# Attention phase, full-attention layer: the low-part split between two engines, the step of the row-maximum transpose, and the result additions spread over two steps

A Trainium2 kernel in raw Bass, reviewed for correctness before it was run.

## The reference

~~~python
import numpy as np
import jax
import jax.numpy as jnp
def _softmax(x, axis=-1):
    return jax.nn.softmax(x, axis=axis)
def _gelu(x):
    return jax.nn.gelu(x, approximate=True)
def _silu(x):
    return jax.nn.silu(x)
def _sigmoid(x):
    return jax.nn.sigmoid(x)
def _layernorm(x, axis=-1, eps=1e-05):
    m = jnp.mean(x, axis=axis, keepdims=True)
    v = jnp.var(x, axis=axis, keepdims=True)
    return (x - m) / jnp.sqrt(v + eps)
def _scatter_add(tgt, idx, src, axis=0):
    return tgt.at[idx].add(src)
def _segment_sum(src, seg, n):
    return jax.ops.segment_sum(src, seg, n)
kernel_name = 'mk_conv_preact_d2_conv_nhwc768_r2_c73782'
def setup_inputs(seed: int=0):
    np.random.seed(seed)
    _w = jnp.asarray
    def _rec_inputs():
        import jax
        import jax.numpy as jnp
        _gk = jax.random.key(seed)
        x = -0.0005058 + 1 * jax.random.normal(jax.random.fold_in(_gk, 1), (2, 48, 48, 384), jnp.float32)
        return x
    x = _rec_inputs()
    def _L0_conv_setup():
        import jax, jax.numpy as jnp
        import numpy as np
        D_MODEL = 384
        D_HEAD = 32
        N_HEADS = D_MODEL // D_HEAD
        KERNEL = 7
        NEG_INF = -1e+30
        def make_neighbourhood_mask(kernel_h, kernel_w, canvas_h, canvas_w):
            h_ramp = jnp.arange(canvas_h)
            w_ramp = jnp.arange(canvas_w)
            h_pos, w_pos = jnp.meshgrid(h_ramp, w_ramp, indexing='ij')
            start_h = jnp.clip(h_pos - kernel_h // 2, 0, canvas_h - kernel_h)[..., None, None]
            end_h = start_h + kernel_h
            start_w = jnp.clip(w_pos - kernel_w // 2, 0, canvas_w - kernel_w)[..., None, None]
            end_w = start_w + kernel_w
            h_range = h_ramp.reshape(1, 1, canvas_h, 1)
            w_range = w_ramp.reshape(1, 1, 1, canvas_w)
            mask = (h_range >= start_h) & (h_range < end_h) & (w_range >= start_w) & (w_range < end_w)
            return mask.reshape(canvas_h * canvas_w, canvas_h * canvas_w)
        key = jax.random.key(seed)
        k1, k2, k3, k4, k5, k6 = jax.random.split(key, 6)
        x = jax.random.normal(k1, (2, 48, 48, D_MODEL), dtype=jnp.float32)
        registers = jax.random.normal(k2, (16, D_MODEL), dtype=jnp.float32)
        scale = 1.0 / np.sqrt(D_MODEL)
        qkv_w = jax.random.normal(k3, (3 * D_MODEL, D_MODEL), dtype=jnp.float32) * scale
        qkv_b = jax.random.normal(k4, (3 * D_MODEL,), dtype=jnp.float32) * 0.01
        out_w = jax.random.normal(k5, (D_MODEL, D_MODEL), dtype=jnp.float32) * scale
        out_b = jax.random.normal(k6, (D_MODEL,), dtype=jnp.float32) * 0.01
        return {'x': x, 'registers': registers, 'qkv_w': qkv_w, 'qkv_b': qkv_b, 'out_w': out_w, 'out_b': out_b}
    _L0_conv_all = _L0_conv_setup()
    _L0_conv_in = {k: v for k, v in _L0_conv_all.items() if k in ('registers', 'qkv_w', 'qkv_b', 'out_w', 'out_b')}
    del _L0_conv_all
    def _L1_conv_setup():
        import jax, jax.numpy as jnp
        import numpy as np
        NUM_HEADS = 12
        def _rel_pos_table(rel_pos, size):
            coords = jnp.arange(size)[:, None] - jnp.arange(size)[None, :] + (size - 1)
            return rel_pos[coords]
        key = jax.random.key(seed)
        ks = jax.random.split(key, 7)
        B, H, W, C = (8, 32, 32, 384)
        hd = C // NUM_HEADS
        return {'x': jax.random.normal(ks[0], (B, H, W, C), jnp.float32), 'qkv_w': jax.random.normal(ks[1], (3 * C, C), jnp.float32) * 0.02, 'qkv_b': jax.random.normal(ks[2], (3 * C,), jnp.float32) * 0.02, 'proj_w': jax.random.normal(ks[3], (C, C), jnp.float32) * 0.02, 'proj_b': jax.random.normal(ks[4], (C,), jnp.float32) * 0.02, 'rel_pos_h': jax.random.normal(ks[5], (2 * H - 1, hd), jnp.float32) * 0.02, 'rel_pos_w': jax.random.normal(ks[6], (2 * W - 1, hd), jnp.float32) * 0.02}
    _L1_conv_all = _L1_conv_setup()
    _L1_conv_in = {k: v for k, v in _L1_conv_all.items() if k in ('qkv_w', 'qkv_b', 'proj_w', 'proj_b', 'rel_pos_h', 'rel_pos_w')}
    del _L1_conv_all
    return {'x': x, 'L0_conv_registers': _L0_conv_in['registers'], 'L0_conv_qkv_w': _L0_conv_in['qkv_w'], 'L0_conv_qkv_b': _L0_conv_in['qkv_b'], 'L0_conv_out_w': _L0_conv_in['out_w'], 'L0_conv_out_b': _L0_conv_in['out_b'], 'L1_conv_qkv_w': _L1_conv_in['qkv_w'], 'L1_conv_qkv_b': _L1_conv_in['qkv_b'], 'L1_conv_proj_w': _L1_conv_in['proj_w'], 'L1_conv_proj_b': _L1_conv_in['proj_b'], 'L1_conv_rel_pos_h': _L1_conv_in['rel_pos_h'], 'L1_conv_rel_pos_w': _L1_conv_in['rel_pos_w']}
def reference(x, L0_conv_registers, L0_conv_qkv_w, L0_conv_qkv_b, L0_conv_out_w, L0_conv_out_b, L1_conv_qkv_w, L1_conv_qkv_b, L1_conv_proj_w, L1_conv_proj_b, L1_conv_rel_pos_h, L1_conv_rel_pos_w):
    import jax
    import jax.numpy as jnp
    def _L0_conv_ref(x, registers, qkv_w, qkv_b, out_w, out_b):
        import jax, jax.numpy as jnp
        import numpy as np
        D_MODEL = 384
        D_HEAD = 32
        N_HEADS = D_MODEL // D_HEAD
        KERNEL = 7
        NEG_INF = -1e+30
        def make_neighbourhood_mask(kernel_h, kernel_w, canvas_h, canvas_w):
            h_ramp = jnp.arange(canvas_h)
            w_ramp = jnp.arange(canvas_w)
            h_pos, w_pos = jnp.meshgrid(h_ramp, w_ramp, indexing='ij')
            start_h = jnp.clip(h_pos - kernel_h // 2, 0, canvas_h - kernel_h)[..., None, None]
            end_h = start_h + kernel_h
            start_w = jnp.clip(w_pos - kernel_w // 2, 0, canvas_w - kernel_w)[..., None, None]
            end_w = start_w + kernel_w
            h_range = h_ramp.reshape(1, 1, canvas_h, 1)
            w_range = w_ramp.reshape(1, 1, 1, canvas_w)
            mask = (h_range >= start_h) & (h_range < end_h) & (w_range >= start_w) & (w_range < end_w)
            return mask.reshape(canvas_h * canvas_w, canvas_h * canvas_w)
        n, h, w, _ = x.shape
        nh, e = (N_HEADS, D_HEAD)
        s = h * w
        r = registers.shape[0]
        qkv = x @ qkv_w.T + qkv_b
        qkv = qkv.reshape(n, h, w, 3, nh, e)
        qkv = qkv.transpose(3, 0, 4, 1, 2, 5).reshape(3, n, nh, s, e)
        q, k, v = (qkv[0], qkv[1], qkv[2])
        reg_kv = registers @ qkv_w[D_MODEL:].T + qkv_b[D_MODEL:]
        reg_kv = reg_kv.reshape(r, 2, nh, e).transpose(1, 2, 0, 3)
        reg_k = jnp.broadcast_to(reg_kv[0][None], (n, nh, r, e))
        reg_v = jnp.broadcast_to(reg_kv[1][None], (n, nh, r, e))
        k_cat = jnp.concatenate([k, reg_k], axis=-2)
        v_cat = jnp.concatenate([v, reg_v], axis=-2)
        mask = make_neighbourhood_mask(KERNEL, KERNEL, h, w)
        mask_cat = jnp.concatenate([mask, jnp.ones((s, r), dtype=bool)], axis=-1)
        scale = 1.0 / jnp.sqrt(jnp.asarray(e, dtype=x.dtype))
        scores = jnp.einsum('bnqe,bnke->bnqk', q, k_cat) * scale
        scores = jnp.where(mask_cat[None, None], scores, NEG_INF)
        attn = jax.nn.softmax(scores, axis=-1)
        o = jnp.einsum('bnqk,bnke->bnqe', attn, v_cat)
        o = o.transpose(0, 2, 1, 3).reshape(n, h, w, nh * e)
        return o @ out_w.T + out_b
    def _L1_conv_ref(x, qkv_w, qkv_b, proj_w, proj_b, rel_pos_h, rel_pos_w):
        import jax, jax.numpy as jnp
        import numpy as np
        NUM_HEADS = 12
        def _rel_pos_table(rel_pos, size):
            coords = jnp.arange(size)[:, None] - jnp.arange(size)[None, :] + (size - 1)
            return rel_pos[coords]
        B, H, W, C = x.shape
        nh = NUM_HEADS
        hd = C // nh
        scale = hd ** (-0.5)
        N = H * W
        qkv = jnp.einsum('bhwc,oc->bhwo', x, qkv_w) + qkv_b
        qkv = qkv.reshape(B, N, 3, nh, hd).transpose(2, 0, 3, 1, 4)
        qkv = qkv.reshape(3, B * nh, N, hd)
        q, k, v = (qkv[0], qkv[1], qkv[2])
        q = q * scale
        attn = jnp.einsum('bqd,bkd->bqk', q, k)
        Rh = _rel_pos_table(rel_pos_h, H)
        Rw = _rel_pos_table(rel_pos_w, W)
        r_q = q.reshape(B * nh, H, W, hd)
        rel_h = jnp.einsum('bhwc,hkc->bhwk', r_q, Rh)
        rel_w = jnp.einsum('bhwc,wkc->bhwk', r_q, Rw)
        attn = (attn.reshape(B * nh, H, W, H, W) + rel_h[:, :, :, :, None] + rel_w[:, :, :, None, :]).reshape(B * nh, N, N)
        attn = jax.nn.softmax(attn, axis=-1)
        out = jnp.einsum('bqk,bkd->bqd', attn, v)
        out = out.reshape(B, nh, H, W, hd).transpose(0, 2, 3, 1, 4).reshape(B, H, W, C)
        out = jnp.einsum('bhwc,oc->bhwo', out, proj_w) + proj_b
        return out
    def _gn(v, G=32, eps=1e-05):
        B_, H_, W_, C_ = v.shape
        g = v.reshape(B_, H_, W_, G, C_ // G)
        m = jnp.mean(g, axis=(1, 2, 4), keepdims=True)
        s = jnp.var(g, axis=(1, 2, 4), keepdims=True)
        return ((g - m) / jnp.sqrt(s + eps)).reshape(v.shape)
    def _ln_c(v, eps=1e-06):
        m = jnp.mean(v, axis=-1, keepdims=True)
        s = jnp.var(v, axis=-1, keepdims=True)
        return (v - m) / jnp.sqrt(s + eps)
    def _ln_t(v, eps=1e-05):
        m = jnp.mean(v, axis=-1, keepdims=True)
        s = jnp.var(v, axis=-1, keepdims=True)
        return (v - m) / jnp.sqrt(s + eps)
    def _to_tokens(v):
        B_, H_, W_, C_ = v.shape
        return v.reshape(B_, H_ * W_, C_)
    def _from_tokens(t, like):
        return t.reshape(like.shape)
    x = x + _L0_conv_ref(_gn(x), L0_conv_registers, L0_conv_qkv_w, L0_conv_qkv_b, L0_conv_out_w, L0_conv_out_b)
    x = x + _L1_conv_ref(_gn(x), L1_conv_qkv_w, L1_conv_qkv_b, L1_conv_proj_w, L1_conv_proj_b, L1_conv_rel_pos_h, L1_conv_rel_pos_w)
    return x
_drawn_inputs = setup_inputs
def setup_inputs(seed=0):
    import zlib
    import numpy as np
    out = dict(_drawn_inputs(seed))
    spreads = {}
    factors = {'L0_conv_qkv_b': 6.238,
     'L0_conv_out_b': 5.218,
     'L1_conv_qkv_w': 4.283,
     'L1_conv_qkv_b': 7.631,
     'L1_conv_proj_w': 3.289,
     'L1_conv_proj_b': 2.91,
     'L1_conv_rel_pos_h': 8.0,
     'L1_conv_rel_pos_w': 8.0}
    for name, (base, spread) in spreads.items():
        noise = np.random.default_rng([zlib.crc32(name.encode()), seed]).standard_normal(out[name].shape)
        drawn = base * np.exp(spread * noise) if base else spread * noise
        out[name] = jnp.asarray(drawn.astype(out[name].dtype))
    for name, factor in factors.items():
        out[name] = (out[name] * factor).astype(out[name].dtype)
    return out
~~~

## The kernel before

This version passed the check below.

Parts that the change does not touch are left out, as marked.

~~~python
from contextlib import ExitStack
import numpy as np
import concourse.bass as bass
from concourse import mybir
F32 = mybir.dt.float32
F16 = mybir.dt.float16
BF16 = mybir.dt.bfloat16
ACT = mybir.ActivationFunctionType
ALU = mybir.AluOpType
AX = mybir.AxisListType
B, SIDE, C = 2, 48, 384
TOK = SIDE * SIDE
ALL = B * TOK
HEADS, D = 12, 32
REGS, WINDOW = 16, 7
CT = C // 128
GROUPS = 32
HPT = 128 // D
EPS = 1e-5
W_SCALE = 64.0
INV_SCALE = 4096.0
Q_SCALE = float(D) ** -0.5
KR, KC = 8, 16
NA, NS = SIDE // KR, SIDE // KC
TILES = NA * NS
STRIP = SIDE * KC
UNIT = KR * SIDE
PIECE = 384
PIECES = TOK // PIECE
QT = UNIT // 128
HALO = WINDOW // 2
VW = 2 * D + 1
BIG = 32768.0
STAGES = HEADS * B
B_ROWS = 2 * SIDE + 1
M_ROW = 2 * SIDE
def due(count):
    return not isinstance(count, int) or count > 0
def each_stage(engine, stage):
    for b in range(B):
# ... lines 41 to 46 left out
def window_of(tile, size, limit):
    return max(0, tile * size - HALO), min(limit, (tile + 1) * size + HALO)
def rects(a):
    out = []
# ... lines 51 to 102 left out
def norm_and_project(nc, ctx, x, values, layer, dram, sem):
    w_hi = ctx.enter_context(nc.sbuf_tensor(f"w_hi{layer}", [128, CT, 3 * C], F16))
    w_lo = ctx.enter_context(nc.sbuf_tensor(f"w_lo{layer}", [128, CT, 3 * C], F16))
# ... lines 106 to 108 left out
def group_norm(nc, ctx, x, w_hi, w_lo, layer, dram, sem):
    w = ctx.enter_context(nc.sbuf_tensor(f"w{layer}", [128, CT, 3 * C], F32))
    regs = ctx.enter_context(nc.sbuf_tensor(f"regs{layer}", [128, CT * REGS], F32))
    normed = ctx.enter_context(nc.sbuf_tensor(f"gn_out{layer}", [128, 3, TOK // 3], F32))
# ... lines 113 to 121 left out
    stats = ctx.enter_context(nc.sbuf_tensor(f"stats{layer}", [128, CT * B * NA, 6], F32))
    chan = ctx.enter_context(nc.sbuf_tensor(f"chan{layer}", [128, CT * B, 2], F32))
    share = ctx.enter_context(nc.sbuf_tensor(f"share{layer}", [128, CT, C], F32))
    means = ctx.enter_context(nc.sbuf_tensor(f"means{layer}", [128, CT, B], F32))
    second = ctx.enter_context(nc.sbuf_tensor(f"second{layer}", [128, CT, B], F32))
    off = ctx.enter_context(nc.sbuf_tensor(f"off{layer}", [128, CT, B], F32))
    gmean = ctx.enter_context(nc.sbuf_tensor(f"gmean{layer}", [128, CT, B], F32))
    gvar = ctx.enter_context(nc.sbuf_tensor(f"gvar{layer}", [128, CT, B], F32))
    sd = ctx.enter_context(nc.sbuf_tensor(f"sd{layer}", [128, CT, B], F32))
    rstd = ctx.enter_context(nc.sbuf_tensor(f"rstd{layer}", [128, CT, B], F32))
    sums = ctx.enter_context(nc.psum_tensor(f"sums{layer}", [128, 2, 512], F32))
# ... lines 133 to 146 left out
    with nc.Block() as block:
# ... lines 148 to 160 left out
        def _(dve):
# ... lines 162 to 183 left out
            nc.vector.tensor_tensor(second[:, :, :], off[:, :, :], by_chan[:, :, :, 1],
                                    ALU.add).then_inc(second_ready, 1)
            dve.wait_ge(var_sum, 1)
            nc.vector.tensor_scalar(gvar[:, :, :], sums[:, 1, 0:CT * B].rearrange("p (t b) -> p t b", b=B),
                                    EPS, None, ALU.add).then_inc(var_ready, 1)
            dve.wait_ge(sd_ready, 1)
            link(nc.vector.reciprocal(rstd[:, :, :], sd[:, :, :]))
# ... lines 191 to 238 left out
def project(nc, ctx, x, w_hi, w_lo, values, layer, dram, sem):
    regs = REGS if layer == 0 else 0
    bias = ctx.enter_context(nc.sbuf_tensor(f"bias{layer}", [128, 2 * CT], F32))
    q_bias = ctx.enter_context(nc.sbuf_tensor(f"q_bias{layer}", [128, CT], F32))
    v_bias = ctx.enter_context(nc.sbuf_tensor(f"v_bias{layer}", [128, C], F32))
    full = ctx.enter_context(nc.sbuf_tensor(f"full{layer}", [128, 3, UNIT], F32))
    v_full = ctx.enter_context(nc.sbuf_tensor(f"v_full{layer}", [128, 3, C], F32))
    high = ctx.enter_context(nc.sbuf_tensor(f"high{layer}", [128, 2, TOK + REGS], F16))
    low = ctx.enter_context(nc.sbuf_tensor(f"low{layer}", [128, 2, TOK + REGS], F16))
    other = ctx.enter_context(nc.sbuf_tensor(f"other{layer}", [128, 2, TOK + REGS], F16))
    acc = ctx.enter_context(nc.psum_tensor(f"acc{layer}", [128, 8, 512], F32))
# ... lines 250 to 270 left out
    def by_row(buf, a):
        if a == NA:
            return buf[:, TOK:TOK + REGS]
        rows = UNIT // KC
        c, r = a * rows // SIDE, a * rows % SIDE
        return buf[:, 0:TOK].rearrange("p (r c s) -> p c r s", c=NS, s=KC)[:, c, r:r + rows]
    def as_rows(ap, a):
        return ap if a == NA else ap.rearrange("p (r s) -> p r s", s=KC)
# ... lines 279 to 295 left out
    with nc.Block() as block:
        @block.sync
        def _(sp):
# ... lines 299 to 301 left out
            for i, (m, b) in enumerate(blocks):
# ... lines 303 to 305 left out
                par = i % 2
                heads = slice((m % CT) * HPT, (m % CT + 1) * HPT)
                n = TOK + (regs if chunks(m, b) > NA else 0)
                if reordered(done):
# ... lines 310 to 317 left out
        def _(pe):
            n = 0
            for m, b in blocks:
                cols = slice(m * 128, (m + 1) * 128)
                for a in range(chunks(m, b)):
                    if n >= 4:
# ... lines 324 to 332 left out
                    n += 1
            cols = slice(2 * C, 3 * C)
            for n, (b, j) in enumerate(v_tiles):
                if n >= 4:
# ... lines 337 to 371 left out
        def _(dve):
# ... lines 373 to 389 left out
            for n, (b, j) in enumerate(v_tiles):
# ... lines 391 to 395 left out
                nc.vector.scalar_tensor_tensor(v_full[0:p, n % 3, :], acc[0:p, 4 + n % 4, 0:C], 1.0 / W_SCALE,
                                               v_bias[0:p, :], ALU.mult, ALU.add).then_inc(v_full_ready, 1)
        @block.gpsimd
        def _(pool):
# ... lines 400 to 424 left out
def position_bias(nc, ctx, dram, sem):
    GQ = 4
    NG = SIDE // GQ
    table32 = ctx.enter_context(nc.sbuf_tensor("table32", [128, 2, 2 * SIDE], F32))
    table_hi = ctx.enter_context(nc.sbuf_tensor("table_hi", [128, 2, 2 * SIDE], F16))
    table = ctx.enter_context(nc.sbuf_tensor("table", [128, 2, 2 * SIDE], F16))
    q = ctx.enter_context(nc.sbuf_tensor("bias_q", [128, 2, B, TOK], F16))
    hi = ctx.enter_context(nc.sbuf_tensor("bias_hi", [SIDE, 2, B, TOK], F16))
    lo = ctx.enter_context(nc.sbuf_tensor("bias_lo", [SIDE, 2, B, TOK], F16))
    acc = ctx.enter_context(nc.psum_tensor("bias_acc", [128, 8, 512], F32))
# ... lines 435 to 451 left out
    with nc.Block() as block:
        @block.sync
        def _(sp):
            for part in range(3):
                sp.dma_start(table32[part * D:(part + 1) * D, :, 0:2 * SIDE - 1], dram["tables"]).then_inc(tables_in, 16)
            def load(h, par):
                sp.dma_start(q[0:3 * D, par], dram["q_parts"][bass.ds(h, 1)].rearrange("o p d b n -> (o p d) b n")).then_inc(q_in[par], 16)
            def store(h, axis):
# ... lines 460 to 465 left out
                else:
                    for part, buf in enumerate((hi, lo)):
                        dst = dram["col_bias"][bass.ds(h, 1), part * KC:(part + 1) * KC]
                        sp.dma_start(dst.rearrange("o p c b n -> (o c) p b n"), buf[:, 1]).then_inc(stored[1], 16)
            def two_heads(h, more):
# ... lines 471 to 495 left out
                            pe.wait_ge(lo_ready, h * 2 * NG + n - 7)
                        for j in range(GQ):
                            x = g * GQ + j
                            dst = acc[0:SIDE, n % 8, 0:B * GQ * SIDE] \
                                .rearrange("p (b g x) -> p b g x", b=B, g=GQ)[:, :, j]
                            src = q[0:3 * D, par].rearrange("p b (r w) -> p b r w", w=SIDE)
                            src = src[:, :, x, :] if axis == 0 else src[:, :, :, x]
                            last = nc.tensor.matmul(dst, table[0:3 * D, axis, SIDE - 1 - x:2 * SIDE - 1 - x], src,
                                                    start=True, stop=True)
                        last.then_inc(acc_ready, 1)
            two_heads(0)
            with pe.Fori(1, HEADS // 2) as pair:
                two_heads(pair)
        @block.scalar
        def _(act):
            def head(h):
                for n, (axis, g) in enumerate(groups()):
                    if g == 0 and due(h):
                        act.wait_ge(stored[axis], h * 32)
                    act.wait_ge(acc_ready, h * 2 * NG + n + 1)
                    nc.scalar.activation(placed(hi, axis, g), banked(n, axis), ACT.Identity).then_inc(hi_ready, 1)
            head(0)
            with act.Fori(1, HEADS) as h:
                head(h)
        @block.vector
        def _(dve):
            dve.wait_ge(tables_in, 48)
            used = table32[0:3 * D, :, 0:2 * SIDE - 1]
            parts = table_hi[0:3 * D, :, 0:2 * SIDE - 1]
            nc.vector.tensor_copy(parts, used).then_inc(table_hi_ready, 1)
            dve.wait_ge(table_hi_ready, 1)
            nc.vector.tensor_copy(table[0:3 * D, :, 0:2 * SIDE - 1], parts).then_inc(table_hi_ready, 1)
            dve.wait_ge(table_hi_ready, 2)
            nc.vector.tensor_tensor(table[D:2 * D, :, 0:2 * SIDE - 1], table32[D:2 * D, :, 0:2 * SIDE - 1],
                                    table_hi[D:2 * D, :, 0:2 * SIDE - 1], ALU.subtract).then_inc(table_ready, 2)
            with dve.Fori(0, HEADS) as h:
                for n, (axis, g) in enumerate(groups()):
                    dve.wait_ge(hi_ready, h * 2 * NG + n + 1)
                    nc.vector.tensor_tensor(placed(lo, axis, g), banked(n, axis), placed(hi, axis, g),
                                            ALU.subtract).then_inc(lo_ready, 1)
def attention(nc, ctx, x, values, layer, dram, sem):
    local = layer == 0
    keys_n = TOK + (REGS if local else 0)
    key_tiles = TILES + (1 if local else 0)
    PAIRS = TILES // 2
    PITCH = max(rect_width(a, c) for a in range(NA) for c in range(NS))
    SLOT = NS * PITCH + UNIT if local else 2 * UNIT
    RING = 3
    LAG = 2
    PER_UNIT = 1 if local else PAIRS
    STEPS = NA * PER_UNIT
    SCORES = STEPS * (NS + 1 if local else 1)
    BY_DVE = 256
    SUM_ROW = 2 * D if local else 3 * D
    STEP_PIECES = QT if local else 2
    UNIT_PIECES = STEP_PIECES * PER_UNIT
    ROW_STEP = min(5, PER_UNIT - 1)
    BEFORE_ROW = ROW_STEP * STEP_PIECES
    LATE = NA - (2 if local else 1)
    UNIT_BANKS = UNIT_PIECES + 1
    q_a = ctx.enter_context(nc.sbuf_tensor(f"q_a{layer}", [128, 2, NS, TOK], F16))
    q_b = ctx.enter_context(nc.sbuf_tensor(f"q_b{layer}", [B_ROWS, 2, TOK], F16))
    k_a = ctx.enter_context(nc.sbuf_tensor(f"k_a{layer}", [128, 2, keys_n], F16))
    k_b = ctx.enter_context(nc.sbuf_tensor(f"k_b{layer}", [B_ROWS, NA + 1, 128], F16))
    q_m = ctx.enter_context(nc.sbuf_tensor(f"q_m{layer}", [128, 2, TOK], F16))
    k_m = ctx.enter_context(nc.sbuf_tensor(f"k_m{layer}", [128, 2, keys_n], F16))
    v = ctx.enter_context(nc.sbuf_tensor(f"v{layer}", [128, 2, key_tiles, VW], F16))
    ident = ctx.enter_context(nc.sbuf_tensor(f"ident{layer}", [128, 128], F16))
    prob = ctx.enter_context(nc.sbuf_tensor(f"prob{layer}", [128, RING, SLOT], F32))
    prob_low = ctx.enter_context(nc.sbuf_tensor(f"prob_low{layer}", [128, RING, SLOT], F16))
    part_max = ctx.enter_context(nc.sbuf_tensor(f"part_max{layer}", [128, QT, PIECES], F32))
    tile_max = ctx.enter_context(nc.sbuf_tensor(f"tile_max{layer}", [128, 2, QT], F32))
    neg_max = ctx.enter_context(nc.sbuf_tensor(f"neg_max{layer}", [128, QT], F16))
    max_row = ctx.enter_context(nc.sbuf_tensor(f"max_row{layer}", [QT, NA, 128], F16))
    warm = ctx.enter_context(nc.sbuf_tensor(f"warm{layer}", [1, 1], F32))
    result = x[0:D + 1].rearrange("p t n -> p (t n)")[:, 0:2 * TOK].rearrange("p (b n) -> p b n", b=B)
    scores = ctx.enter_context(nc.psum_tensor(f"scores{layer}", [128, 4, 512], F32))
    max_acc = ctx.enter_context(nc.psum_tensor(f"max_acc{layer}", [128, 2, 512], F32))
    out_acc = ctx.enter_context(nc.psum_tensor(f"out_acc{layer}", [128, 2, 512], F32))
    first_in = sem(f"first_in{layer}")
    consts_in = sem(f"consts_in{layer}")
    main_in = [sem(f"main_in{layer}_{i}") for i in range(2)]
    max_in = [sem(f"max_in{layer}_{i}") for i in range(2)]
    score_ready = sem(f"score_ready{layer}")
    prob_ready = sem(f"prob_ready{layer}")
    low_by_dve = sem(f"low_by_dve{layer}")
    low_by_pool = sem(f"low_by_pool{layer}")
    prob_used = sem(f"prob_used{layer}")
    bank_filled = sem(f"bank_filled{layer}")
    bank_read = sem(f"bank_read{layer}")
    tile_max_ready = sem(f"tile_max_ready{layer}")
    neg_ready = sem(f"neg_ready{layer}")
    rows_in = [sem(f"rows_in{layer}_{i}") for i in range(2)]
    rows_copied = sem(f"rows_copied{layer}")
    first_added = sem(f"first_added{layer}")
    result_ready = sem(f"result_ready{layer}")
    result_out = [sem(f"result_out{layer}_{i}") for i in range(2)]
    FIRST = 16 * (3 if local else 2)
    CONSTS = 16 * (1 + (2 * 3 + 2 if local else 2 + 1))
    MAIN = 16 * (4 if local else 5)
    MAX = 16 * (2 if local else 4)
    RESULT = 16
    ROWS = 16 * QT
    def piece_use(stage, i):
        u, j = i // UNIT_PIECES, i % UNIT_PIECES
        if isinstance(stage, int) and stage == 0 and u == 0:
            return i, i % 2
        within = u * UNIT_BANKS - 1 + j + (1 if j >= BEFORE_ROW else 0)
        return stage * (NA * UNIT_BANKS) + within, within % 2
    def row_use(stage, u):
        within = (u + 1) * UNIT_BANKS - 1
        if not (isinstance(stage, int) and stage == STAGES - 1 and u == NA - 1):
            within += BEFORE_ROW
        return stage * (NA * UNIT_BANKS) + within, within % 2
    def near(a, c):
        return *window_of(a, KR, SIDE), *window_of(c, KC, SIDE)
    def in_rows(bank):
        return bank.rearrange("p (r c s) -> p r c s", c=NS, s=KC)
    def in_strips(rows, b, a):
        return result[rows, b].rearrange("p (c r s) -> p r c s", c=NS, s=KC)[:, a * KR:(a + 1) * KR]
    def is_first(n):
        return isinstance(n, int) and n == 0
    def is_last(n):
        return isinstance(n, int) and n == STAGES - 1
    with nc.Block() as block:
        @block.sync
        def _(sp):
# ... lines 623 to 644 left out
            def load_max(h, b):
# ... lines 646 to 649 left out
                sp.dma_start(k_m[0:D, b], src.rearrange("o d n -> (o d) n")).then_inc(max_in[b], 16)
                if not local:
                    sp.dma_start(q_m[D:D + SIDE, b],
                                 dram["row_bias"][bass.ds(h, 1), 0:SIDE, b].rearrange("o p n -> (o p) n")) \
# ... lines 654 to 657 left out
            def store(h, b):
                sp.wait_ge(result_ready, (h * B + b + 1) * NA)
                sp.dma_start(dram["sums"][:, bass.ds(h, 1), b].rearrange("p o n -> (p o) n"),
                             result[:, b]).then_inc(result_out[b], 16)
# ... lines 662 to 686 left out
            def stage(h, b):
                n = h * B + b
                place_rows(n, b, True)
                if not is_last(n) and not is_last(n + 1 if isinstance(n, int) else n):
                    sp.wait_ge(bank_read, piece_use(n, NA * UNIT_PIECES - 1)[0] + 1)
                    load_max(h + 1, b)
                if not is_last(n):
                    if not is_first(n):
                        sp.wait_ge(prob_used, n * STEPS)
                    load_main(h + b, 1 - b)
                if not is_first(n):
                    store(h - (1 - b), 1 - b)
                if not is_last(n):
                    place_rows(n + 1, 1 - b, False)
            each_stage(sp, stage)
# ... lines 702 to 705 left out
        def _(pe):
            def max_pieces(stage, b, k, part):
                for i in range(k * STEP_PIECES + part, (k + 1) * STEP_PIECES if part else k * STEP_PIECES + 1):
                    use, bank = piece_use(stage, i)
                    if due(use - 1):
# ... lines 711 to 731 left out
            def key_product(bank, tile, queries_a, queries_b, b):
                kind = tile % NA if tile < TILES else NA
                rows = 128 if tile < TILES else REGS
                nc.tensor.matmul(bank, k_a[:, b, tile * 128:tile * 128 + rows], queries_a, start=True, stop=False)
                return nc.tensor.matmul(bank, k_b[:, kind, 0:rows], queries_b, start=False, stop=True)
            def row_is_placed(n, a):
                if a in (0, LATE):
# ... lines 739 to 751 left out
            def weighted_full(n, b, p):
# ... lines 753 to 755 left out
                if k == 0 and due(n * NA + a - 1):
                    pe.wait_ge(result_ready, n * NA + a - 1)
                high = prob[:, p % RING, :].bitcast(BF16)[:, 1::2]
                low = prob_low[:, p % RING, :]
                for j in range(2):
                    tile = 2 * k + j
                    cut = slice(j * UNIT, (j + 1) * UNIT)
                    last = value_products(out_acc[:, a % 2, 0:UNIT], v[:, b, tile, :], high[:, cut], low[:, cut],
                                          tile == 0, tile == TILES - 1)
                last.then_inc(prob_used, 1)
# ... lines 766 to 773 left out
            def scores_local(n, b, a):
                row_is_placed(n, a)
                cut = slice(a * UNIT, (a + 1) * UNIT)
                for c in range(NS + 1):
                    if due(n * SCORES + (a - 1) * (NS + 1) + c + 1):
# ... lines 779 to 791 left out
            def weighted_local(n, b, a):
                pe.wait_ge(low_by_dve, n * STEPS + a + 1)
                pe.wait_ge(low_by_pool, n * STEPS + a + 1)
                if due(n * NA + a - 1):
                    pe.wait_ge(result_ready, n * NA + a - 1)
                high = prob[:, a % RING, :].bitcast(BF16)[:, 1::2]
                low = prob_low[:, a % RING, :]
                sums = out_acc[:, a % 2, 0:UNIT]
                cut = slice(NS * PITCH, NS * PITCH + UNIT)
                value_products(sums, v[0:REGS, b, TILES, :], high[0:REGS, cut], low[0:REGS, cut], True, False)
                todo = rects(a)
                for i, (c, ka, r0, r1, lo, hi, at) in enumerate(todo):
                    w = (r1 - r0) * (hi - lo)
                    cut = slice(c * PITCH + at, c * PITCH + at + w)
                    dst = sums.rearrange("p (r w) -> p r w", w=SIDE)[:, r0:r1, lo:hi]
                    last = value_products(dst, v[:, b, c * NA + ka, :], high[:, cut], low[:, cut],
# ... lines 808 to 812 left out
            for u in range(NA):
                for k in range(PER_UNIT):
                    if u > 0 and k == ROW_STEP:
                        row_of_max(0, u - 1)
                    max_pieces(0, 0, u * PER_UNIT + k, 0)
                    max_pieces(0, 0, u * PER_UNIT + k, 1)
            def stage(h, b):
                n = h * B + b
                pe.wait_ge(main_in[b], (h + 1) * MAIN)
                if not is_last(n):
                    pe.wait_ge(max_in[1 - b], (h + 1 + b) * MAX)
                for k in range(STEPS):
                    compute(n, b, k)
                    if k % PER_UNIT == ROW_STEP:
                        if k < PER_UNIT:
                            row_of_max(n, NA - 1)
                        elif not is_last(n):
                            row_of_max(n + 1, k // PER_UNIT - 1)
                    if not is_last(n):
                        max_pieces(n + 1, 1 - b, k, 0)
                    if k >= LAG:
                        use(n, b, k - LAG)
                    elif not is_first(n):
                        use(n - 1, 1 - b, k - LAG + STEPS)
                    if not is_last(n):
                        max_pieces(n + 1, 1 - b, k, 1)
            pe.wait_ge(consts_in, CONSTS)
            each_stage(pe, stage)
            for k in range(STEPS - LAG, STEPS):
                use(STAGES - 1, 1, k)
        @block.scalar
        def _(act):
            def take_result(h, b, a):
                n = h * B + b
                act.wait_ge(prob_used, n * STEPS + (a + 1) * PER_UNIT)
                if a == 0 and due(h):
                    act.wait_ge(result_out[b], h * RESULT)
                for bank, rows in ((out_acc[0:D, a % 2, 0:UNIT], slice(0, D)),
                                   (out_acc[SUM_ROW:SUM_ROW + 1, a % 2, 0:UNIT], slice(D, D + 1))):
                    nc.scalar.activation(in_strips(rows, b, a), in_rows(bank), ACT.Identity).then_inc(rows_copied, 1)
            act.wait_ge(first_in, FIRST)
            nc.scalar.activation(warm[:, :], ident[0:1, 0:1], ACT.Exp)
            def exps(n, k):
                free = n * STEPS + k - RING + 1
                for c in range(NS + 1 if local else 1):
                    act.wait_ge(score_ready, n * SCORES + k * (SCORES // STEPS) + c + 1)
                    if c == 0 and due(free):
                        act.wait_ge(prob_used, free)
                    if local:
                        p = 128 if c < NS else REGS
                        w = rect_width(k, c) if c < NS else UNIT
                        dst, src = prob[0:p, k % RING, c * PITCH:c * PITCH + w], scores[0:p, c, 0:w]
                    else:
                        dst = prob[:, k % RING, :].rearrange("p (j n) -> p j n", j=2)
                        src = scores[:, 2 * (k % 2):2 * (k % 2) + 2, 0:UNIT]
                    nc.scalar.activation(dst, src, ACT.Exp).then_inc(prob_ready, 1)
            def stage(h, b):
                n = h * B + b
                for k in range(STEPS):
                    exps(n, k)
                    u = (k - LAG) // PER_UNIT
                    if (k - LAG) % PER_UNIT == PER_UNIT - 1:
                        if u >= 0:
                            take_result(h, b, u)
                        elif not is_first(n):
                            take_result(h - (1 - b), 1 - b, NA + u)
            each_stage(act, stage)
            for a in range(NA - (LAG - 1) // PER_UNIT - 1, NA):
                take_result(HEADS - 1, 1, a)
        def add_rows(n, b, a):
            dst = in_strips(slice(0, D), b, a)
            nc.vector.wait_ge(rows_copied, 2 * (n * NA + a + 1))
            add = nc.vector.tensor_tensor(dst, in_rows(out_acc[D:2 * D, a % 2, 0:UNIT]), dst, ALU.add)
            if not local:
                add.then_inc(first_added, 1)
                nc.vector.wait_ge(first_added, n * NA + a + 1)
                add = nc.vector.tensor_tensor(dst, in_rows(out_acc[2 * D:3 * D, a % 2, 0:UNIT]), dst, ALU.add)
            add.then_inc(result_ready, 1)
        def low_part(engine, n, k, done):
            ours = engine is nc.vector
            if local:
                of_dve = (0, 2) if k % 2 == 0 else (0,)
                parts = of_dve if ours else [c for c in range(NS + 1) if c not in of_dve]
            else:
                parts = (0,)
            for c in parts:
                if local:
                    p = 128 if c < NS else REGS
                    cut = slice(c * PITCH, c * PITCH + (rect_width(k, c) if c < NS else UNIT))
                else:
                    p = 128
                    cut = slice(0, BY_DVE) if ours else slice(BY_DVE, SLOT)
                engine.wait_ge(prob_ready, n * SCORES + k * (SCORES // STEPS) + c + 1)
                last = engine.tensor_tensor(prob_low[0:p, k % RING, cut], prob[0:p, k % RING, cut],
                                            prob[0:p, k % RING, :].bitcast(BF16)[:, 1::2][:, cut], ALU.subtract)
            last.then_inc(done, 1)
        @block.vector
        def _(dve):
            def maxima(stage, k):
                for i in range(k * STEP_PIECES, (k + 1) * STEP_PIECES):
                    use, bank = piece_use(stage, i)
                    dve.wait_ge(bank_filled, use + 1)
                    if local:
                        r0, r1, c0, c1 = near(k, i % QT)
                        w = (r1 - r0) * (c1 - c0) + REGS
                        dst = tile_max[:, k % 2, i % QT:i % QT + 1]
                    else:
                        w, j = PIECE, i % UNIT_PIECES
                        dst = part_max[:, j // PIECES, j % PIECES:j % PIECES + 1]
                    nc.vector.reduce_max(dst, max_acc[:, bank, 0:w], axis=AX.X).then_inc(bank_read, 1)
            def unit_max(stage, u):
                unit = stage * NA + u
                dve.wait_ge(bank_read, piece_use(stage, (u + 1) * UNIT_PIECES - 1)[0] + 1)
                if not local:
                    nc.vector.reduce_max(tile_max[:, u % 2], part_max[:, :, :], axis=AX.X).then_inc(tile_max_ready, 1)
                    dve.wait_ge(tile_max_ready, unit + 1)
                nc.vector.tensor_scalar(neg_max[:, :], tile_max[:, u % 2], -1.0, None, ALU.mult).then_inc(neg_ready, 1)
            def add_last_rows(n, b, k):
                u = (k - 1 - LAG) // PER_UNIT
                if (k - 1 - LAG) % PER_UNIT == PER_UNIT - 1:
                    if u >= 0:
                        add_rows(n, b, u)
                    elif not is_first(n):
                        add_rows(n - 1, 1 - b, NA + u)
            def take_row(stage, u):
                use, bank = row_use(stage, u)
                dve.wait_ge(bank_filled, use + 1)
                if u in (0, LATE) and due(stage):
                    dve.wait_ge(rows_in[u == LATE], ROWS * stage)
                nc.vector.tensor_copy(max_row[:, u], max_acc[0:QT, bank, 0:128]).then_inc(bank_read, 1)
            for u in range(NA):
                for k in range(PER_UNIT):
                    if u > 0 and k == ROW_STEP:
                        take_row(0, u - 1)
                    maxima(0, u * PER_UNIT + k)
                unit_max(0, u)
            def stage(h, b):
                n = h * B + b
                for k in range(STEPS):
                    if k >= 1:
                        low_part(nc.vector, n, k - 1, low_by_dve)
                    elif not is_first(n):
                        low_part(nc.vector, n - 1, STEPS - 1, low_by_dve)
                    if local:
                        add_last_rows(n, b, k)
                    if k % PER_UNIT == ROW_STEP:
                        if k < PER_UNIT:
                            take_row(n, NA - 1)
                        elif not is_last(n):
                            take_row(n + 1, k // PER_UNIT - 1)
                    if not is_last(n):
                        maxima(n + 1, k)
                    if not is_last(n) and k % PER_UNIT == PER_UNIT - 1:
                        unit_max(n + 1, k // PER_UNIT)
                    if not local:
                        add_last_rows(n, b, k)
            each_stage(dve, stage)
            low_part(nc.vector, STAGES - 1, STEPS - 1, low_by_dve)
            for a in range(NA - LAG // PER_UNIT - 1, NA):
                add_rows(STAGES - 1, 1, a)
        @block.gpsimd
        def _(pool):
            def stage(h, b):
                for k in range(STEPS):
                    low_part(nc.gpsimd, h * B + b, k, low_by_pool)
            each_stage(pool, stage)
def mix(nc, ctx, x, layer, dram, sem):
    w = ctx.enter_context(nc.sbuf_tensor(f"ow{layer}", [128, CT, C], F32))
    w_hi = ctx.enter_context(nc.sbuf_tensor(f"ow_hi{layer}", [128, CT, C], F16))
    w_lo = ctx.enter_context(nc.sbuf_tensor(f"ow_lo{layer}", [128, CT, C], F16))
    bias = ctx.enter_context(nc.sbuf_tensor(f"ob{layer}", [128, CT], F32))
    spread = ctx.enter_context(nc.sbuf_tensor(f"spread{layer}", [2 * HEADS, CT, 128], F16))
    totals = ctx.enter_context(nc.sbuf_tensor(f"totals{layer}", [128, HEADS * ALL // 128], F32))
    inverse = ctx.enter_context(nc.sbuf_tensor(f"inverse{layer}", [128, HEADS * ALL // 128], F32))
    scaled = ctx.enter_context(nc.sbuf_tensor(f"scaled{layer}", [128, HEADS * ALL // 128], F32))
    inverse_parts = ctx.enter_context(nc.sbuf_tensor(f"inverse_parts{layer}", [128, 2, HEADS * ALL // 128], F16))
    by_head = ctx.enter_context(nc.sbuf_tensor(f"by_head{layer}", [2 * HEADS, ALL], F16))
    heads = ctx.enter_context(nc.sbuf_tensor(f"heads{layer}", [128, 3, CT, UNIT], F32))
    normed = ctx.enter_context(nc.sbuf_tensor(f"normed{layer}", [128, CT, UNIT], F32))
    normed_hi = ctx.enter_context(nc.sbuf_tensor(f"normed_hi{layer}", [128, 2, CT, UNIT], F16))
    normed_lo = ctx.enter_context(nc.sbuf_tensor(f"normed_lo{layer}", [128, 2, CT, UNIT], F16))
    mixed = ctx.enter_context(nc.sbuf_tensor(f"mixed{layer}", [128, 2, CT, UNIT], F32))
    acc = ctx.enter_context(nc.psum_tensor(f"mix_acc{layer}", [128, 4, 512], F32))
    factor = ctx.enter_context(nc.psum_tensor(f"factor{layer}", [128, 4, 512], F32))
    w_in = sem(f"ow_in{layer}")
    w_steps = sem(f"ow_steps{layer}")
    w_lo_ready = sem(f"ow_lo_ready{layer}")
    consts_in = sem(f"mix_consts_in{layer}")
    totals_in = sem(f"totals_in{layer}")
    inverse_steps = sem(f"inverse_steps{layer}")
    inverse_out = sem(f"inverse_out{layer}")
    by_head_in = sem(f"by_head_in{layer}")
    unit_in = [sem(f"unit_in{layer}_{i}") for i in range(3)]
    factor_ready = sem(f"factor_ready{layer}")
    normed_ready = sem(f"normed_ready{layer}")
    normed_hi_ready = sem(f"normed_hi_ready{layer}")
    normed_lo_ready = sem(f"normed_lo_ready{layer}")
    acc_ready = sem(f"mix_acc_ready{layer}")
    mixed_ready = sem(f"mixed_ready{layer}")
    added = sem(f"added{layer}")
    out_done = sem(f"out_done{layer}")
    UNITS = B * NA
    src_x = dram["x"] if layer == 0 else dram["x1"]
    dst_x = dram["x1"] if layer == 0 else dram["out"]
    def columns(ap, u):
        return ap[:, u * UNIT:(u + 1) * UNIT].rearrange("(t p) n -> p t n", p=128)
    with nc.Block() as block:
        @block.sync
        def _(sp):
            sp.dma_start(totals[:, :], dram["sums"][D].rearrange("h b n -> (h b n)")
                         .rearrange("(p n) -> p n", p=128)).then_inc(totals_in, 16)
            def load(u):
# ... lines 1025 to 1052 left out
        def _(dve):
# ... lines 1054 to 1075 left out
            for u in range(UNITS):
# ... lines 1077 to 1079 left out
                dst = x[:, :, u * UNIT:(u + 1) * UNIT]
                nc.vector.tensor_tensor(dst, mixed[:, u % 2], dst, ALU.add).then_inc(added, 1)
        @block.scalar
        def _(act):
# ... lines 1084 to 1105 left out
        def _(pe):
# ... lines 1107 to 1117 left out
            for u in range(UNITS):
# ... lines 1119 to 1121 left out
                for to in range(CT):
                    n = u * CT + to
                    cols = slice(to * 128, (to + 1) * 128)
                    dst = acc[:, n % 4, 0:UNIT]
                    if n >= 4:
# ... lines 1127 to 1133 left out
def build(nc, dram):
    def scratch(name, shape, dtype):
        dram[name] = nc.dram_tensor(name, shape, dtype, kind="Internal").ap()
# ... lines 1137 to 1145 left out
    with ExitStack() as whole:
        x = whole.enter_context(nc.sbuf_tensor("x", [128, CT, ALL + REGS], F32))
        values = whole.enter_context(nc.sbuf_tensor("values", [128, HEADS, B * TILES + 1, VW], F16))
        for layer in range(2):
            def phase(work, *args):
                with ExitStack() as ctx:
                    def sem(name):
                        return ctx.enter_context(nc.semaphore(name))
# ... lines 1154 to 1159 left out
def kernel(**inputs):
# ... lines 1161 to 1181 left out
    dram = {name: nc.dram_tensor("in_" + name, a.shape, mybir.dt.from_np(a.dtype), kind="ExternalInput").ap()
            for name, a in arrays.items()}
    dram["out"] = nc.dram_tensor("out_x", (C, ALL), F32, kind="ExternalOutput").ap()
# ... lines 1185 to 1189 left out
~~~

## The change

The change rebalances work in the second layer's attention. VectorE takes 208 of the 768 columns of each low part and GpSimd takes the other 560. The two additions that fold three PSUM row groups into the result now run one step apart, so VectorE no longer waits on its own first addition immediately after issuing it. The row-of-maxima transpose moves from step 5 to step 6 of each unit. The first layer should behave exactly as before.

~~~diff
--- before.py
+++ after.py
@@ -544,13 +544,14 @@
     LAG = 2
     PER_UNIT = 1 if local else PAIRS
     STEPS = NA * PER_UNIT
     SCORES = STEPS * (NS + 1 if local else 1)
-    BY_DVE = 256
+    BY_DVE = 208
+    ADDITIONS = 1 if local else 2
     SUM_ROW = 2 * D if local else 3 * D
     STEP_PIECES = QT if local else 2
     UNIT_PIECES = STEP_PIECES * PER_UNIT
-    ROW_STEP = min(5, PER_UNIT - 1)
+    ROW_STEP = min(6, PER_UNIT - 1)
     BEFORE_ROW = ROW_STEP * STEP_PIECES
     LATE = NA - (2 if local else 1)
     UNIT_BANKS = UNIT_PIECES + 1
     q_a = ctx.enter_context(nc.sbuf_tensor(f"q_a{layer}", [128, 2, NS, TOK], F16))
@@ -878,17 +879,17 @@
                             take_result(h - (1 - b), 1 - b, NA + u)
             each_stage(act, stage)
             for a in range(NA - (LAG - 1) // PER_UNIT - 1, NA):
                 take_result(HEADS - 1, 1, a)
-        def add_rows(n, b, a):
+        def add_rows(n, b, a, part):
             dst = in_strips(slice(0, D), b, a)
-            nc.vector.wait_ge(rows_copied, 2 * (n * NA + a + 1))
-            add = nc.vector.tensor_tensor(dst, in_rows(out_acc[D:2 * D, a % 2, 0:UNIT]), dst, ALU.add)
-            if not local:
-                add.then_inc(first_added, 1)
+            if part == 0:
+                nc.vector.wait_ge(rows_copied, 2 * (n * NA + a + 1))
+            else:
                 nc.vector.wait_ge(first_added, n * NA + a + 1)
-                add = nc.vector.tensor_tensor(dst, in_rows(out_acc[2 * D:3 * D, a % 2, 0:UNIT]), dst, ALU.add)
-            add.then_inc(result_ready, 1)
+            rows = slice((part + 1) * D, (part + 2) * D)
+            nc.vector.tensor_tensor(dst, in_rows(out_acc[rows, a % 2, 0:UNIT]), dst, ALU.add) \
+                .then_inc(result_ready if part == ADDITIONS - 1 else first_added, 1)
         def low_part(engine, n, k, done):
             ours = engine is nc.vector
             if local:
                 of_dve = (0, 2) if k % 2 == 0 else (0,)
@@ -927,14 +928,15 @@
                     nc.vector.reduce_max(tile_max[:, u % 2], part_max[:, :, :], axis=AX.X).then_inc(tile_max_ready, 1)
                     dve.wait_ge(tile_max_ready, unit + 1)
                 nc.vector.tensor_scalar(neg_max[:, :], tile_max[:, u % 2], -1.0, None, ALU.mult).then_inc(neg_ready, 1)
             def add_last_rows(n, b, k):
-                u = (k - 1 - LAG) // PER_UNIT
-                if (k - 1 - LAG) % PER_UNIT == PER_UNIT - 1:
-                    if u >= 0:
-                        add_rows(n, b, u)
-                    elif not is_first(n):
-                        add_rows(n - 1, 1 - b, NA + u)
+                for part in range(ADDITIONS):
+                    u, rest = divmod(k - 1 - part - LAG, PER_UNIT)
+                    if rest == PER_UNIT - 1:
+                        if u >= 0:
+                            add_rows(n, b, u, part)
+                        elif not is_first(n):
+                            add_rows(n - 1, 1 - b, NA + u, part)
             def take_row(stage, u):
                 use, bank = row_use(stage, u)
                 dve.wait_ge(bank_filled, use + 1)
                 if u in (0, LATE) and due(stage):
@@ -968,9 +970,10 @@
                         add_last_rows(n, b, k)
             each_stage(dve, stage)
             low_part(nc.vector, STAGES - 1, STEPS - 1, low_by_dve)
             for a in range(NA - LAG // PER_UNIT - 1, NA):
-                add_rows(STAGES - 1, 1, a)
+                for part in range(ADDITIONS):
+                    add_rows(STAGES - 1, 1, a, part)
         @block.gpsimd
         def _(pool):
             def stage(h, b):
                 for k in range(STEPS):
~~~

## The check

The check is the build for the chip, then a run in the instruction-level simulator with its race detector on. The run must end, and the outputs must be finite and agree with the reference within bounds. The ways it can end:

A. it passes
B. a data race: two accesses to the same memory (SBUF, PSUM or DRAM) that nothing orders, a PSUM bank conflict among them
C. a semaphore race: a wait that different increments can meet, or an increment or clear that is not ordered with a wait and can change what the wait sees
D. deadlock or hang: instructions wait on each other for ever, whether the build finds the cycle, the simulator stops, or the run times out
E. NaN or inf turns up in an output or on the way
F. wrong values: finite, but they differ from the reference by more than the check allows
G. a read of memory that was never written or still holds another tile's data, or an access out of bounds
H. the build refuses the kernel: no space, an operand or instruction that the hardware rules do not allow, or a check of the builder such as low-precision accumulation
I. the chip stops the program with an error

## The review, before the run

Constants for layer 1: `PER_UNIT` = 9, `STEPS` = 54, `STEP_PIECES` = 2, `UNIT_PIECES` = 18, `UNIT_BANKS` = 19, `ROW_STEP` = 6, `BEFORE_ROW` = 12, `ADDITIONS` = 2. In layer 0, `PER_UNIT` = 1 keeps `ROW_STEP` at 0, `ADDITIONS` is 1 and `BY_DVE` is unused. There `divmod(k - 3, 1)` gives u = k-3 as before, and the single part increments `result_ready`.

**Split additions, the place that deserves the least trust.**
- Part 0 runs where (k-3) % 9 == 8, so k = 2, 11, …, 47. Part 1 runs at k = 3, 12, …, 48.
- Units 0 to 4 finish both parts inside their own stage. Unit 5 finishes at steps 2 and 3 of the next stage, or in the tail loop, where `range(NA - LAG // PER_UNIT - 1, NA)` is just a = 5.
- In stage 0, u = -1 is skipped for both parts by `is_first`.
- Each of the 24 stages gives 6 increments of `first_added` and 6 of `result_ready`, 144 each. The last store's wait of 144 is met.
- Part 1 reads what part 0 wrote. `nc.vector.wait_ge(first_added, n * NA + a + 1)` orders them, and only VectorE increments that semaphore, in unit order.
- The row slices are D:2D and 2D:3D, the same as before, and the order of summation is unchanged.

**`out_acc` reuse.** PE overwrites bank a % 2 for unit a+2 after `pe.wait_ge(result_ready, n * NA + a - 1)`, which for that unit means unit a's part 1 is done. Part 1 itself follows part 0, which waited on both ScalarE copies through `rows_copied`. While part 1 of unit a reads its bank, PE is at unit a+1 in the other bank. This closes the PSUM conflict and the early overwrite.

**Deadlock.** PE waits for unit a-2 at its step 9a+2, while part 1 of that unit runs at VectorE step 9a-6. Across a stage boundary, a = 0 needs only the previous stage's units 0 to 4, the last of them at step 48. a = 1 needs unit 5, done at step 3, and PE asks at step 11. Part 1's own wait is only on VectorE's own earlier work, and by the steps above no new cycle appears.

**`result` buffer.** The store waits for `(h * B + b + 1) * NA` of `result_ready`, now incremented by the second addition only, so it cannot read a half-summed strip. ScalarE rewrites the same `b` two stages later, behind `result_out`. Strips of different units are disjoint.

**`max_acc` numbering.**
- Stage 0, unit 0 uses 0 to 17. Unit 1 uses 18 to 29 for pieces 0 to 11, 30 for the row and 31 to 36 for pieces 12 to 17. Unit 2 starts at 37.
- PE and VectorE both put the row before the two pieces of step 6, which are pieces 12 and 13, matching `BEFORE_ROW`.
- At a stage boundary, unit 0's row is use 114(n+1)+11, between +10 and +12. The last stage's row takes 113 within its stage, right after 112.
- The stage stride of 114 is even, so banks alternate.

**`neg_max`.** `unit_max` rewrites it at step 8. `take_row` at step 6 already waited for `bank_filled` of the PE transpose that reads it, so the single buffer holds.

**Row placement.** Row 4 of the next stage is now taken at step 51, still before that stage starts. Row 5 is taken at step 6 and used at step 45. SP blocks one step longer in `place_rows(n, b, True)`; nothing before PE's step 45 depends on that placement. The waits shown on `bank_read` and `bank_filled` derive from `row_use` and `piece_use`, so they move together. The body of `place_rows` is not shown.

**Low part.** Columns 0:208 and 208:768 are disjoint and cover `SLOT`. The boundary is at byte 416 of an fp16 row, which satisfies element alignment (the Trainium skill, "SBUF — State Buffer"). Each engine increments its own semaphore once per step. Slot reuse goes through `prob_used` and `prob_ready`, both unchanged, and 54 % 3 = 0 keeps the ring aligned across stages.

**Operands and numerics.** The additions take one PSUM and one SBUF input, as before. No dtype or rounding changes.

Chances: A 94%, B 2%, C 1%, D 1%, E 0.3%, F 1%, G 0.2%, H 0.4%, I 0.1%.

Forecast: A

## The result

The version passed the check.

## Which parts matter

Each of these was run through the same check:

- the change without its part at lines 552 to 552 (from `ROW_STEP = min(5, PER_UNIT - 1)`) of the kernel before: passed the check

## Why

The change touches three things in layer 1: when the additions run, at which step the row of maxima is taken, and the column split of the low part. The full version passed, and so did the version that keeps the old `ROW_STEP = min(5, PER_UNIT - 1)`. The other two parts therefore pass the check with either step.

**First addition before second.** Both update the same strip of `result` on VectorE. Part 0 of unit u runs at step 9u+11 and part 1 at step 9u+12. Program order alone should not be relied on: the Trainium skill, "VectorE: DVE Perf Modes", reports stale reads between two consecutive VectorE instructions with no semaphore, and says that the vendor's compiler treats a same-engine read after write as needing one. The order comes from `nc.vector.wait_ge(first_added, n * NA + a + 1)`. Each unit adds one to `first_added`, in unit order, so a wait one lower could be met before part 0 of that unit finished.

**Finished sums and `out_acc`.** PE reuses bank a % 2 behind `pe.wait_ge(result_ready, n * NA + a - 1)`, and SP stores behind `(h * B + b + 1) * NA`. Both need one increment per unit, from the last addition. `.then_inc(result_ready if part == ADDITIONS - 1 else first_added, 1)` gives that: 24 × 6 = 144. Had part 0 also raised `result_ready`, the count would run at twice the waits. PE could then overwrite a bank still to be read, and SP could store a half-summed strip.

**The delay itself.** Part 1 of unit a-2 falls at VectorE step 9a-6, and PE asks for it at step 9a+2. Unit 5 finishes at step 3 of the next stage, and PE asks at step 11. The extra step cannot close a cycle.

**The ends.** Unit 5 of the last stage falls past step 53, so the tail must do both parts. `for part in range(ADDITIONS):` there does so. With part 0 alone in the tail, `result_ready` would stop at 143 and a wait for 144 would never end.

**Row of maxima.** `piece_use` and `row_use` both use `BEFORE_ROW`, which follows from `ROW_STEP`. At 6 it is 12, so the row comes after pieces 0 to 11. PE issues `row_of_max` and VectorE `take_row` ahead of that step's pieces. A fixed 10 left in `BEFORE_ROW` would have put the numbering out of step with the issue order. `neg_max` is rewritten at step 8, after `take_row` has waited for the transpose that reads it.

**Low part.** `slice(0, BY_DVE)` and `slice(BY_DVE, SLOT)` share one constant, so the 768 columns have neither gap nor overlap, and each engine still signals once per step.

**Layer 0.** `ADDITIONS` is 1, `ROW_STEP` stays 0 and `BY_DVE` is not used.

Not run: the change without the split additions, without the new `BY_DVE`, or with the new `ROW_STEP` alone. The body of `place_rows` and parts of PE's code are left out above. No time was measured, so the gain from the new balance is open.

## On a chip

The pass does not show how VectorE and GpSimd share time on a chip: by the Trainium skill, "SBUF — State Buffer", a VectorE instruction with two SBUF inputs contends with a GpSimd instruction that reads SBUF, and both low-part subtractions are of that kind. By the code, this should change only speed, since the semaphores order the slots. Nothing shown is a chip run.

## The review in hindsight

The forecast was right. The deciding step was to place both parts of every unit on the step grid ("Part 0 runs where (k-3) % 9 == 8") and to set them against PE's waits and the tail loop. That closed the counts, the bank reuse and the deadlock together. Recounting the `max_acc` uses around the new row position closed the other real risk. The run without the `ROW_STEP` part shows that the old step works too; it does not test the new numbering, which the pass of the full version does.

There is one gap in the argument. "SP blocks one step longer in `place_rows(n, b, True)`; nothing before PE's step 45 depends on that placement" covers the placement itself, but not the transfers queued behind it on SP. The shown `stage` function would have closed this. `load_max` there serves stage n+2, and `load_main` serves stage n+1. The store's wait for `result_ready` is met at VectorE step 3 of stage n, before the row at step 6. ScalarE needs that store only at stage n+1, unit 0.

One phrase is loose: "unit 0's row" at a stage boundary is the row taken during unit 0, which belongs to unit 5 of the stage before.

## What to carry to other kernels

When a pair of dependent operations is split over two loop steps, recount every semaphore the pair raised: only the last may signal "done", and keep a wait or an explicit drain between the two even when both run on VectorE. Check the steps where the second half crosses a stage boundary, and check that the tail does both halves. When an operation moves to another step, check that its buffer numbering comes from the same constant as its issue order, and that the single buffers it reads are rewritten only behind a wait for that read.
